# A change to a kernel

A Trainium2 kernel in raw Bass. Each change is traced through the code before it is run; then its result is given, and at the end why.

## The inputs

From the reference program:

~~~python
kernel_name = 'mk_adaln_attn_ffn_d2_seqx_r8_71c9fd'
~~~

The reference program's inputs, by name, type and shape:

~~~text
x: float32 [64, 32, 512]
itok_B_78_3631: int32 [64]
itok_B_0_4: int32 [64]
itok_B_6_15: int32 [64]
itok_B_0_7: int32 [64]
L0_cond_log_dt: float32 [32]
L0_cond_C: float32 [32, 64, 2]
L0_cond_log_A_real: float32 [32, 64]
L0_cond_A_imag: float32 [32, 64]
L0_cond_D: float32 [32]
L0_attn_wq: float32 [512, 6144]
L0_attn_wkv: float32 [512, 8256]
L0_attn_wo: float32 [4096, 512]
L0_cond2_weight: float32 [512, 512]
L0_cond2_bias: float32 [512]
L0_cond2_lora_A: float32 [5, 512, 32]
L0_cond2_lora_B: float32 [512, 32]
L0_ffn_w_gate: float32 [8, 170, 64]
L0_ffn_w_up: float32 [8, 170, 64]
L0_ffn_w_down: float32 [8, 64, 170]
L1_cond_base_weight: float32 [512, 512]
L1_cond_base_bias: float32 [512]
L1_cond_lora_A_w: float32 [32, 16, 512]
L1_cond_lora_B_w: float32 [32, 512, 16]
L1_attn_bv_q: float32 [4, 128]
L1_attn_bv_k: float32 [4, 128]
L1_attn_bv_v: float32 [4, 128]
L1_cond2_W: float32 [512, 512]
L1_cond2_Wr: float32 [8, 512]
L1_cond2_A: float32 [8, 16, 512]
L1_cond2_B: float32 [8, 512, 16]
L1_ffn_W_base: float32 [512, 512]
L1_ffn_b_base: float32 [512]
L1_ffn_W_router: float32 [8, 512]
L1_ffn_b_router: float32 [8]
L1_ffn_lora_A: float32 [8, 512, 16]
L1_ffn_lora_B: float32 [8, 16, 512]
~~~

## The kernel

This version passes the check below. Parts that the changes do not touch are left out, as marked.

~~~python
from contextlib import ExitStack
import numpy as np
import concourse.bass as bass
from concourse import mybir
F32 = mybir.dt.float32
F32R = mybir.dt.float32r
I32 = mybir.dt.int32
U32 = mybir.dt.uint32
ACT = mybir.ActivationFunctionType
ALU = mybir.AluOpType
AX_X = mybir.AxisListType.X
P = 128
BATCH, SEQ, DIM = 64, 32, 512
TOK = BATCH * SEQ
KC = DIM // P
TT = 512
NT = TOK // TT
SUBS = TT // P
BPT = TT // SEQ
HEADS, DH, DQ = 32, 128, 192
GH = 2
# ... lines 22 to 25 left out
NST = 64
LI, LJ = 16, 32
RROW = DIM + P
OCT, OH, OD = 8, 170, 64
HID = OCT * OH
HT = -(-HID // P)
# ... lines 32 to 35 left out
LAB, LR = 5, 32
# ... lines 37 to 40 left out
NE, ER = 8, 16
# ... lines 42 to 61 left out
def constant_table():
    p = np.arange(P)
    part = p // NST
# ... lines 65 to 67 left out
    quarter = np.zeros((P, 2 * LI + LJ))
# ... lines 69 to 93 left out
    at, n = {}, 0
    for name, a in fields.items():
        at[name] = (n, n + a.shape[1])
# ... lines 97 to 107 left out
def build_program(nc, t):
    _, CONST = constant_table()
    ctx = ExitStack()
    with ctx:
        def sb(stack, name, shape, dt=F32):
            return stack.enter_context(nc.sbuf_tensor(name, shape, dt))
        def sem(stack, name):
            return stack.enter_context(nc.semaphore(name))
        def overlaid(stack, name, shape):
            with nc.sbuf_tensor(f"{name}_f32", shape, F32) as plain:
                pass
            return plain, sb(stack, name, shape, F32R)
        resid = sb(ctx, "resid", [P, KC, TOK])
        consts = sb(ctx, "consts", [P, t["consts"].shape[1]])
        psum = ctx.enter_context(nc.psum_tensor("psum", [P, 8, TT], F32))
        kernel_rows = nc.dram_tensor("kernel_rows", [SEQ, RROW], F32, kind="Internal").ap()
        def const(name):
            a, b = CONST[name]
            return consts[:, a:b]
# ... lines 127 to 134 left out
            "rows": sb(ctx, "gather_rows", [P, BATCH // ABATCH], U32),
# ... lines 136 to 144 left out
        s4d_and_convolution(nc, t, sb, sem, const, consts, resid, psum, kernel_rows, later, hw, v_tok)
        attention(nc, t, sb, sem, overlaid, const, mm3, resid, psum, kept_raw, kept, hw, v_tok)
        attn.close()
        later["ranks_raw"], later["ranks"] = overlaid(ctx, "ranks", [P, 4, TT])
        octonion_ffn(nc, t, sb, sem, overlaid, const, mm3, resid, psum, kept_raw, kept, later)
        layer_one(nc, t, sb, sem, const, mm3, resid, psum, kept_raw, kept, later)
def wait_apart(engine, semaphore, value, passed):
    engine.wait_ge(semaphore, value)
    engine.sem_inc(passed, 1)
def chained(engine, semaphore):
    n = [0]
    def then(ins):
        n[0] += 1
        ins.then_inc(semaphore, 1)
        engine.wait_ge(semaphore, n[0])
    def tt(out, a, b, op):
        then(engine.tensor_tensor(out, a, b, op))
    def ts(out, a, s1, s2, op0, op1=None):
        then(engine.tensor_scalar(out, a, s1, s2, op0, *(() if op1 is None else (op1,))))
    def stt(out, a, s, b, op0, op1):
        then(engine.scalar_tensor_tensor(out=out, in0=a, scalar=s, in1=b, op0=op0, op1=op1))
    return then, tt, ts, stt
def exp_minus_1(then, tt, ts, stt, engine, x, em1, two_k, tmp):
    t0, t1, t2 = tmp
    ts(t0, x, 1.4426950408889634, MAGIC, ALU.mult, ALU.add)
    ts(t0, t0, MAGIC, None, ALU.subtract)
    stt(t1, t0, -LN2_HI, x, ALU.mult, ALU.add)
    stt(t1, t0, -LN2_LO, t1, ALU.mult, ALU.add)
    ts(t0, t0, 127.0, 8388608.0, ALU.add, ALU.mult)
    then(engine.tensor_copy(two_k.bitcast(I32), t0))
    ts(t2, t1, 1 / 40320.0, 1 / 5040.0, ALU.mult, ALU.add)
    tt(t2, t2, t1, ALU.mult)
    for c in (1 / 720.0, 1 / 120.0, 1 / 24.0, 1 / 6.0, 0.5, 1.0):
        stt(t2, t2, c, t1, ALU.add, ALU.mult)
    tt(t2, t2, two_k, ALU.mult)
    ts(t0, two_k, 1.0, None, ALU.subtract)
    tt(em1, t2, t0, ALU.add)
def s4d_and_convolution(nc, t, sb, sem, const, consts, resid, psum, kernel_rows, later, hw, v_tok):
# ... lines 183 to 196 stand in the diff
        mask = sb(ctx, "mask", [P, KC, BATCH])
        theta = sb(ctx, "theta", [P, SEQ, NW])
        turns = sb(ctx, "turns", [P, SEQ, NW])
        mag = sb(ctx, "mag", [P, SEQ, LI + LJ])
        left = sb(ctx, "left", [P, SEQ, LI])
        right = sb(ctx, "right", [P, SEQ, LJ])
# ... lines 203 to 216 stand in the diff
        HALFB = BATCH // 2
        y0 = v_tok[:].rearrange("p h t s n -> p (h t s n)").rearrange("p (c b s) -> p c b s", c=KC, s=SEQ)
        u_all = resid[:].rearrange("p c (b s) -> p c b s", s=SEQ)
        overlapping = bass.AP(tensor=kernel_rows.tensor, offset=0, ap=[[RROW, SEQ], [1, P], [1, DIM]])
        base = theta[:].rearrange("p h n -> p (h n)")[:, 0:3 * OCT * OH * OD // P].rearrange("p (w n) -> p w n", w=3)
        ids_i = sb(ctx, "ids_i", [P, ID_COLS], I32)
        ids = sb(ctx, "ids", [P, ID_COLS])
# ... lines 224 to 229 stand in the diff
            sp.dma_start(prm[:], t["s4d"]).then_inc(prm_in, 16)
            sp.dma_start(consts[:], t["consts"]).then_inc(const_in, 16)
# ... lines 232 to 282 stand in the diff
            ang, turn = sk[:, 7, :], sk[:, 2, :]
            then(dve.tensor_copy(ang[:, 0:SEQ], db))
            ts(ang[:, SEQ:], db, 0.5, None, ALU.mult)
            ts(turn, ang, 0.15915494309189535, MAGIC, ALU.mult, ALU.add)
            ts(turn, turn, MAGIC, None, ALU.subtract)
            for part in TWO_PI:
                stt(ang, turn, -part, ang, ALU.mult, ALU.add)
            ts(ang, ang, PI_IN, -PI_IN, ALU.min, ALU.max)
            dve.sem_inc(small_ready, 1)
# ... lines 292 to 354 stand in the diff
            dve.sem_inc(sums_ready, 1)
            ts(l1[:, 44:56], l1[:, 20:32], 0.0, 2.0, ALU.is_ge, ALU.mult)
            ts(l1[:, 44:56], l1[:, 44:56], 1.0, None, ALU.subtract)
            then(dve.tensor_copy(ids[:], ids_i[:]))
            for k in range(2):
                ts(later["label_mask"][:, k, :], ids[:, 0:BATCH], const("labeler")[:, k:k + 1], 0.5, ALU.is_equal, ALU.mult)
            rows_f = ids[:, BATCH:BATCH + BATCH // ABATCH]
            ts(rows_f, rows_f, 0.0, ADA - 1.0, ALU.max, ALU.min)
            ts(rows_f, rows_f, float(AR), const("adapter_rank"), ALU.mult, ALU.add)
            then(dve.tensor_copy(later["rows"][:], rows_f))
            lang = later["lang"][:]
# ... lines 366 to 373 stand in the diff
            ts(ffn[:, 16:19], ffn[:, 10:13], -0.5, None, ALU.mult)
# ... lines 375 to 466 stand in the diff
SUM_OF = {2: 0, 1: 1, 6: 2, 4: 3}
VCOLS = 2 * GH * DH
C2_LO = C2_COLS + KC * 2 * LR
def product_count(g, j):
    if j == 0 and isinstance(g, int) and g == 0:
        return 3
    return g * 7 + PROD_AT[j]
def product_bank(s, j):
    return (s * 7 + (-3, 0, 1, 2, 3, 5, 6)[j]) % 3
def mix_count(g, k):
    return g * 5 + (6 + k)
class HeadWeights:
    def __init__(self, stack, sb, sem, overlaid, kept_raw, kept):
        self.wh_raw, self.wh = overlaid(stack, "wh", [P, 8, 2, 2 * DH])
        self.raw = sb(stack, "raw", [P, 3, KC * 2 * DH])
        self.kept_raw, self.kept = kept_raw, kept
        self.raw_in = [sem(stack, f"raw_in{i}") for i in range(3)]
# ... lines 484 to 495 left out
    def part(self, kind, j, low, plain=False):
        if kind == "V":
            at = j * 2 * VCOLS + low * VCOLS
# ... lines 499 to 503 left out
    def high(self, act, it, kind, js, fresh=False):
        w = self.order(it, kind)
        a11, a12, a21, a22 = self.blocks(kind)
        for j in js:
# ... lines 508 to 515 left out
            act.activation(self.part(kind, j, 0), src, ACT.Copy).then_inc(self.hi_done, 1)
    def sums(self, pool, it, kind, ks, fresh=False):
        w, gp = self.order(it, kind), self.last_user(it, kind)
        a11, a12, a21, a22 = self.blocks(kind)
        s1, s2, s4, s3 = (self.part(kind, j, 1, True) for j in (2, 1, 6, 4))
        for k in ks:
            if k == 0:
# ... lines 523 to 526 left out
                pool.tensor_tensor(s1, a21, a22, ALU.add).then_inc(self.sum_done, 1)
            elif k == 1:
                pool.wait_ge(self.sum_done, w * 4 + 1)
                pool.tensor_tensor(s2, s1, a11, ALU.subtract).then_inc(self.sum_done, 1)
            elif k == 2:
                pool.wait_ge(self.sum_done, w * 4 + 2)
                pool.tensor_tensor(s4, a12, s2, ALU.subtract).then_inc(self.sum_done, 1)
            else:
                if not fresh and kind != "V":
                    pool.wait_ge(self.prod_done, product_count(gp, 4))
                pool.tensor_tensor(s3, a11, a21, ALU.subtract).then_inc(self.sum_done, 1)
    def low(self, pool, it, kind, js):
        w = self.order(it, kind)
        a11, a12, a21, a22 = self.blocks(kind)
        for j in js:
# ... lines 542 to 545 left out
            pool.tensor_tensor(self.part(kind, j, 1), src, self.part(kind, j, 0).bitcast(F32),
                               ALU.subtract).then_inc(self.lo_done, 1)
    def first_low(self, pool, it, kind, fresh=False):
# ... lines 549 to 551 left out
    def last_low(self, pool, it, kind, fresh=False):
# ... lines 553 to 558 left out
        before = {"H0": it * 35, "H1": it * 35 + 7, "H2": it * 35 + 28, "H3": it * 35 + 35}[kind]
# ... lines 560 to 563 left out
    def load_values(self, sp, t, it, q):
        for half, p in ((0, 2), (1, 0)):
            wait_apart(sp, self.lo_done, it * 35 + (21 + 7 * half), self.passed)
            sp.dma_start(self.raw[:, p, :], t["attn_w"][bass.ds(q * 2 + half, 1), :, VOFF:VOFF + KC * GH * DH]
                         .rearrange("g p n -> (g p) n")).then_inc(self.raw_in[p], 16)
def attention(nc, t, sb, sem, overlaid, const, mm3, resid, psum, kept_raw, kept, hw, v_tok):
    QUADS, HALFTOK = HEADS // 4, 2 * TT
    ctx = ExitStack()
    with ctx:
        wo_raw, wo = overlaid(ctx, "wo", [P, 2, GH * DIM])
        qk = sb(ctx, "qk", [P, 2, HALFTOK])
        u2, u3 = sb(ctx, "u2", [P, TT]), sb(ctx, "u3", [P, TT])
# ... lines 576 to 585 left out
        y0 = v_tok[:].rearrange("p h t s n -> p (h t s n)").rearrange("p (c n) -> p c n", c=KC)
# ... lines 587 to 621 left out
        def _(sp):
# ... lines 623 to 626 left out
            def body(it, pair, first=False, turn=False, turned=False, last=False):
                q = it - pair * QUADS
                hw.load_values(sp, t, it, q)
                if turned:
                    sp.wait_ge(y_ready, 14)
                    for c in range(KC):
                        sp.dma_start(resid[:, c, HALFTOK:], t["xT"][c * P:(c + 1) * P, HALFTOK:]).then_inc(x1_in, 16)
# ... lines 634 to 644 left out
            sp.sem_inc(o_in, 16)
            quads(sp, body)
        @block.gpsimd
        def _(pool):
            def out_low(ow):
                pool.wait_ge(wo_hi_done, ow + 1)
                pool.tensor_tensor(wo[:, 1, :], wo_raw[:, 1, :], wo[:, 0, :].bitcast(F32),
                                   ALU.subtract).then_inc(wo_ready, 1)
            def mix(it, s):
# ... lines 654 to 657 left out
                pool.tensor_tensor(u2[:], u2[:], p5, ALU.add).then_inc(c22_done, 1)
# ... lines 659 to 681 left out
            pool.sem_inc(wo_ready, 1)
            quads(pool, body)
            for i in range(4):
                pool.wait_ge(c2_hi_done, i + 1)
                at = slice(C2_LO + i * C2_PIECE, C2_LO + (i + 1) * C2_PIECE)
# ... lines 687 to 690 left out
        def _(act):
# ... lines 692 to 782 left out
            act.sem_inc(exp_done, 1)
            act.sem_inc(o_hi_done, 4)
            act.sem_inc(wo_hi_done, 1)
# ... lines 786 to 793 left out
        def _(dve):
# ... lines 795 to 814 left out
            def mix(it, s, k):
# ... lines 816 to 818 left out
                out, other = ((u2[:], p1), (destination(s, 0, 0), p1), (u3[:], u2[:]),
# ... lines 820 to 830 left out
                def then(ins):
                    n[0] += 1
                    ins.then_inc(soft_step, 1)
                    dve.wait_ge(soft_step, sm * NSOFT + n[0])
# ... lines 835 to 849 left out
            def soft_divide(sm):
                then = chain(sm, 2)
                total, inv = stat[:, 1, :], stat[:, 2, :]
# ... lines 853 to 867 left out
            def add_out(T, m, pair, tile):
                dve.wait_ge(out_done, T * KC + (m + 1))
                part = resid_at(pair, tile, m)
# ... lines 871 to 1150 left out
    pool.tensor_copy(now[:], later["rows"][:, bass.ds(tile * AGROUPS, AGROUPS)]).then_inc(later["rows_copied"], 1)
# ... lines 1152 to 1157 left out
def octonion_ffn(nc, t, sb, sem, overlaid, const, mm3, resid, psum, kept_raw, kept, later):
    ctx = ExitStack()
    with ctx:
# ... lines 1161 to 1187 left out
        A_OFF, B_OFF = KC * DIM, KC * DIM + KC * LAB * LR
# ... lines 1189 to 1202 left out
        with nc.Block() as block:
# ... lines 1204 to 1288 left out
            def _(dve):
# ... lines 1290 to 1303 left out
                def ternary(tile, k):
                    w = min(k, 2)
                    dve.wait_ge(tern_in[k], tile * 16 + 16)
                    dst = tern_dst(k, tile, up_raw, down_raw)
# ... lines 1308 to 1325 left out
                def hidden(tile, last):
# ... lines 1327 to 1338 left out
                    for m in range(KC):
                        dve.wait_ge(down_done, tile * KC + (m + 1))
                        part = cols(resid, m, tile)
# ... lines 1342 to 1362 left out
            def _(pe):
                pe.sem_inc(x_used, KC)
                pe.wait_ge(fifth_ready, 2)
                with pe.Fori(0, NT) as tile:
                    for c in range(KC):
                        pe.wait_ge(x_ready, tile * KC + (c + 1))
                        x = x_hi[:, c, :], x_lo[:, c, :]
                        mm = mm3(pe, psum[:, 0, :], c2(A_OFF + c * LAB * LR), x, c == 0, c == KC - 1)
                        if c == KC - 1:
                            mm.then_inc(rank_done, 1)
                        for i in range(2):
                            mm = pe.matmul(psum[0:2 * LR, 1, :], fifth_a[:, c * 2 * LR:(c + 1) * 2 * LR], x[i],
# ... lines 1375 to 1377 left out
                    for c in range(KC):
                        x = x_hi[:, c, :], x_lo[:, c, :]
                        for m in range(KC):
                            if c == 0:
                                pe.wait_ge(z_saved, tile * KC + (m + 1))
                            mm = mm3(pe, psum[:, 4 + m, :], c2(c * DIM + m * P), x, c == 0, False)
# ... lines 1384 to 1388 left out
                with pe.Fori(0, NT) as tile:
                    def gate_up(h):
# ... lines 1391 to 1393 left out
                        for c in range(KC):
                            if h == 0:
                                pe.wait_ge(z_ready, tile * KC + (c + 1))
                            for w in range(2):
# ... lines 1398 to 1400 left out
                                mm = pe.matmul(out, wt, cols(z, c, tile), start=False, stop=(c == KC - 1))
                        mm.then_inc(up_done, 1)
                    def down_product(h):
# ... lines 1404 to 1408 left out
                        for m in range(KC):
# ... lines 1410 to 1413 left out
                            mm = pe.matmul(psum[:, 4 + m, :], wt, h_lo[0:r, h % 3, :], start=False, stop=(h == HT - 1))
# ... lines 1415 to 1423 left out
def layer_one(nc, t, sb, sem, const, mm3, resid, psum, kept_raw, kept, later):
    NM = 2
    ctx = ExitStack()
    with ctx:
# ... lines 1428 to 1473 left out
        with nc.Block() as block:
# ... lines 1475 to 1484 left out
            def _(pool):
                def low_parts(tile):
                    for c in range(KC):
                        pool.wait_ge(x_hi_done, tile * 2 * KC + (c + 1))
                        pool.tensor_tensor(x_lo[:, c, :], mine(tile, c), x_hi[:, c, :].bitcast(F32),
                                           ALU.subtract).then_inc(x0_ready, 1)
                    pool.wait_ge(b_hi_done, tile + 1)
                    pool.tensor_tensor(b_lo[:], b_raw, b_hi[:].bitcast(F32), ALU.subtract).then_inc(b_ready, 1)
# ... lines 1493 to 1498 left out
                for k, (a, b) in enumerate(L1_PIECES[1:]):
                    pool.wait_ge(prep_step, k + 1)
                    pool.tensor_tensor(w_lo[:, a:b], w_raw[:, a:b], w_hi[:, a:b].bitcast(F32),
                                       ALU.subtract).then_inc(l1_pool_ready, 1)
# ... lines 1503 to 1512 left out
            def _(act):
# ... lines 1514 to 1519 left out
                def work(tile, first=False):
                    act.activation(probe[:], const("count")[:, 0:1], ACT.Sigmoid).then_inc(table_kept, 1)
# ... lines 1522 to 1563 left out
                for c in range(KC):
                    at = slice(c * DIM, (c + 1) * DIM)
                    act.activation(w_hi[:, at], w_raw[:, at], ACT.Copy).then_inc(l1_hi_done, 1)
# ... lines 1567 to 1576 left out
            def _(dve):
                def gate_chain(tile, first):
                    k = [0]
                    def then(*several):
                        for ins in several:
                            k[0] += 1
                            ins.then_inc(gate_step, 1)
                        dve.wait_ge(gate_step, tile * (NG + NS) + (first + k[0]))
# ... lines 1585 to 1591 left out
                def tt(then, out, a, b, op):
                    then(dve.tensor_tensor(out, a, b, op))
                def top2_gates(tile):
# ... lines 1595 to 1600 left out
                    dve.sem_inc(dve_passed, 1)
                    then(*[dve.max(top[:, s, :], lg[:, s, :]) for s in range(SUBS)])
                    dve.sem_inc(dve_passed, 1)
# ... lines 1604 to 1617 left out
                def sparsemax_gates(tile):
# ... lines 1619 to 1624 left out
                    dve.sem_inc(dve_passed, 1)
# ... lines 1626 to 1653 left out
                def x_low(tile, m):
                    dve.wait_ge(x_hi_done, tile * 2 * KC + (KC + m + 1))
                    dve.tensor_tensor(x_lo[:, m, :], mine(tile, m), x_hi[:, m, :].bitcast(F32),
                                      ALU.subtract).then_inc(x_ready, 1)
                dve.sem_inc(out_ready, KC)
                for c in range(KC):
                    at = slice(c * DIM, (c + 1) * DIM)
                    dve.wait_ge(l1_hi_done, c + 1)
                    dve.tensor_tensor(w_lo[:, at], w_raw[:, at], w_hi[:, at].bitcast(F32), ALU.subtract).then_inc(l1_ready, 1)
                def adapter_ranks(tile):
                    for g in range(AGROUPS):
                        dve.wait_ge(a_hi_done, tile * AGROUPS + (g + 1))
                        dve.tensor_tensor(a_lo[:, g, :], psum[:, g, :], a_hi[:, g, :].bitcast(F32),
                                          ALU.subtract).then_inc(a_ready, 1)
# ... lines 1668 to 1673 left out
                    dve.tensor_tensor(r_lo[:], rank, r_hi[:].bitcast(F32), ALU.subtract).then_inc(r_ready, 1)
                with dve.Fori(0, NT) as tile:
# ... lines 1676 to 1688 left out
                    for layer, gates_of in enumerate((top2_gates, sparsemax_gates)):
# ... lines 1690 to 1699 left out
                        dve.tensor_tensor(r_lo[:], rank, r_hi[:].bitcast(F32),
                                          ALU.subtract).then_inc(g_ready, 1)
                        for m in range(KC):
                            if layer == 0:
                                dve.wait_ge(c_hi_done, tile * KC + (m + 1))
                                dve.tensor_tensor(x_lo[:, m, :], psum[:, 4 + m, :], x_hi[:, m, :].bitcast(F32),
                                                  ALU.subtract).then_inc(c_ready, 1)
# ... lines 1707 to 1712 left out
            def _(pe):
                def xs(c):
                    return x_hi[:, c, :], x_lo[:, c, :]
                pe.sem_inc(x_used, KC)
                with pe.Fori(0, NT) as tile:
# ... lines 1718 to 1724 left out
                    GT = TT // AGROUPS
# ... lines 1726 to 1733 left out
                    for g in range(AGROUPS):
                        pe.wait_ge(a_ready, tile * AGROUPS + (g + 1))
                        cols = slice(g * GT, (g + 1) * GT)
                        for c in range(KC):
                            mm = mm3(pe, psum[:, 2, cols], (a_hi[:, g, c * P:(c + 1) * P], a_lo[:, g, c * P:(c + 1) * P]),
                                     (x_hi[:, c, cols], x_lo[:, c, cols]), c == 0, c == KC - 1)
                    mm.then_inc(rank_done, 1)
# ... lines 1741 to 1744 left out
                    for m in range(KC):
                        for g in range(AGROUPS):
                            cols = slice(g * GT, (g + 1) * GT)
                            mm = mm3(pe, psum[:, 4 + m, cols], (b_hi[:, g, m * P:(m + 1) * P], b_lo[:, g, m * P:(m + 1) * P]),
                                     (r_hi[:, cols], r_lo[:, cols]), False, g == AGROUPS - 1)
                        mm.then_inc(base_done, 1)
                    def turn_and_score(m):
# ... lines 1752 to 1759 left out
                        for i in range(SUBS):
                            cols = slice(i * P, (i + 1) * P)
                            mm = pe.matmul(psum[:, 2 + m % 2, cols], bound[:, m, cols], wide[:, m, cols], start=True, stop=True)
                        mm.then_inc(s_done, 1)
                    def attend(m):
                        pe.wait_ge(tok_done, tile * KC + (m + 1))
                        pe.wait_ge(att_done, tile * KC + (m + 1))
                        for i in range(SUBS):
                            cols = slice(i * P, (i + 1) * P)
                            mm = pe.matmul(psum[:, 4 + m, cols], tok[:, m, cols], att[:, m, cols], start=True, stop=True)
                        mm.then_inc(pv_done, 1)
# ... lines 1771 to 1776 left out
                    for layer, (W, A, B) in enumerate((("W2", "A2", "B2"), ("Wf", "Af", "Bf"))):
                        def expert_ranks_and_logits(c):
# ... lines 1779 to 1782 left out
                            mm = mm3(pe, psum[:, 1, :], wt(A, c * P), xs(c), c == 0, c == KC - 1)
                            if c == KC - 1:
                                mm.then_inc(h_done, 1)
                            for i in range(2):
                                mm = pe.matmul(psum[0:2 * NE, 3, :], routers[:, layer, c, :, :].rearrange("p a e -> p (a e)"), xs(c)[i],
                                               start=(c == 0 and i == 0), stop=(c == KC - 1 and i == 1))
                            if c == KC - 1:
                                mm.then_inc(rows_done, 1)
                        def base_products(first, last):
                            for c, m in [(n // KC, n % KC) for n in range(first, last)]:
                                mm = mm3(pe, psum[:, 4 + m, :], wt(W, c * DIM + m * P), xs(c), c == 0, False)
                                if layer == 1 and m == KC - 1:
                                    mm.then_inc(x_used, 1)
# ... lines 1796 to 1800 left out
                        for i in range(SUBS):
                            at = (layer * SUBS + i) * 2 * NE
# ... lines 1803 to 1807 left out
                        for i in range(SUBS):
                            tr = pe.transpose(psum[:, 2, i * P:(i + 1) * P], spread[:, i, :, :].rearrange("p e r -> p (e r)"),
                                              const("ident"))
                        tr.then_inc(gateT_done, 1)
                        base_products(GATES_AT, KC * KC)
                        pe.wait_ge(g_ready, tile * NM + (layer + 1))
                        for m in range(KC):
                            mm3(pe, psum[:, 4 + m, :], wt(B, m * P), (r_hi[:], r_lo[:]), False, True).then_inc(moe_done, 1)
def kernel(**inputs):
    import concourse.bacc as bacc
    from concourse.bass_utils import run_bass_kernel_spmd
    a = {k: np.asarray(v) for k, v in inputs.items()}
    f32 = np.float32
    def chunks(w, width=None):
        return w.reshape(KC, P, -1).transpose(1, 0, 2).reshape(P, -1)
    def flipped(w):
        return w.reshape(KC, P, -1)[:, ::-1].reshape(KC * P, -1)
    def both(w):
# ... lines 1826 to 1831 stand in the diff
                              both(C[..., 0]), both(C[..., 1])], 1)
    skip = np.zeros((LI, SEQ, LJ), f32)
    skip[LI - 1, :, LJ - 1] = a["L0_cond_D"]
    arrays["skip"] = skip.reshape(LI, -1)
    arrays["zeros"] = np.zeros((SEQ, P), f32)
    arrays["lengths"] = np.broadcast_to(a["itok_B_78_3631"].astype(np.int32), (P, BATCH))
    arrays["consts"] = constant_table()[0]
    wq = flipped(a["L0_attn_wq"].reshape(DIM, HEADS, DQ)[:, :, :DH].reshape(DIM, HEADS * DH))
    wkv = flipped(a["L0_attn_wkv"])
    wo = a["L0_attn_wo"].reshape(GROUPS, GH, DH, DIM)
    def grouped(w):
        return w.reshape(KC, P, GROUPS, GH * DH).transpose(2, 1, 0, 3).reshape(GROUPS, P, -1)
    arrays["attn_w"] = np.concatenate([
        grouped(wq), grouped(wkv[:, :HEADS * DH]), grouped(wkv[:, HEADS * DH:2 * HEADS * DH]),
        wo.transpose(0, 2, 1, 3).reshape(GROUPS, P, -1)], 2)
    lora_a = a["L0_cond2_lora_A"].transpose(1, 0, 2).reshape(DIM, LAB * LR)
    lora_b = np.tile(a["L0_cond2_lora_B"].T, (P // LR, 1))
    c2_w = np.concatenate([chunks(a["L0_cond2_weight"].T), chunks(lora_a), lora_b,
                           np.zeros((P, GW - C2_COLS), f32)], 1)
    arrays["attn_w"] = np.concatenate([arrays["attn_w"], c2_w[None]], 0)
# ... lines 1852 to 1892 left out
~~~

## The check

Each version is built for the chip and then run in the instruction-level simulator with its race detector on. The run must end, and the outputs must be finite and agree with the reference within bounds. A version can fail by a data race, a semaphore race, a deadlock, NaN or inf, wrong values, a read of memory that it has not written, or a refusal by the build. The simulator fills memory that was never written with NaN and refuses most reads of bytes that still belong to an earlier tile.

## Change 1, to the kernel above

~~~diff
--- before.py
+++ after.py
@@ -183,14 +183,16 @@
     ctx = ExitStack()
     with ctx:
         NW = 2 * LI + LJ
-        HALF = SEQ // 2
-        NB = 4
+        QUARTERS = 4
+        NB = SEQ // QUARTERS
+        XH, XSLOTS = 4, 4
         PB, NCB = TT // (KC * BATCH), 4
         prm = sb(ctx, "prm", [P, 5, SEQ])
         sk = sb(ctx, "sk", [P, 21, 2 * SEQ])
-        dt, ar = sk[:, 0, 0:SEQ], sk[:, 0, SEQ:]
+        dt, ar = prm[:, 0, :], prm[:, 1, :]
         ai, cr, ci = prm[:, 2, :], prm[:, 3, :], prm[:, 4, :]
         da, db, inv = sk[:, 5, 0:SEQ], sk[:, 6, 0:SEQ], sk[:, 18, 0:SEQ]
+        em1 = sk[:, 9, 0:SEQ]
         ctr, cti = sk[:, 19, 0:SEQ], sk[:, 20, 0:SEQ]
         lensi = sb(ctx, "lensi", [P, BATCH], I32)
         lens = sb(ctx, "lens", [P, BATCH])
@@ -203,14 +205,17 @@
         skip = sb(ctx, "skip", [LI, SEQ * LJ])
         rows = sb(ctx, "rows", [LI, SEQ * LJ])
         hankel = sb(ctx, "hankel", [P, NB, DIM])
+        xh = sb(ctx, "xh", [P, XSLOTS, XH, KC * BATCH])
         prm_in, params_in, x_in, const_in = (sem(ctx, n) for n in ("prm_in", "params_in", "x_in", "const_in"))
         step, pool_step = sem(ctx, "s4d_step"), sem(ctx, "pool_step")
-        small_ready, ct_ready = sem(ctx, "small_ready"), sem(ctx, "ct_ready")
+        small_ready, em1_ready = sem(ctx, "small_ready"), sem(ctx, "em1_ready")
+        mask_ready = sem(ctx, "mask_ready")
         trig_ready, trig_done = sem(ctx, "trig_ready"), sem(ctx, "trig_done")
         mag_ready, mag_done = sem(ctx, "mag_ready"), sem(ctx, "mag_done")
         factors_ready, kernels_done = sem(ctx, "factors_ready"), sem(ctx, "kernels_done")
         rows_ready, rows_stored = sem(ctx, "rows_ready"), sem(ctx, "rows_stored")
         hankel_in = [sem(ctx, f"hankel_in{i}") for i in range(NB)]
+        xh_in = [sem(ctx, f"xh_in{i}") for i in range(XSLOTS)]
         hankel_free = sem(ctx, "hankel_free")
         conv_done, bank_free = sem(ctx, "conv_done"), sem(ctx, "bank_free")
         y_first = sem(ctx, "y_first")
@@ -224,6 +229,9 @@
         ffn, l1 = later["ffn"], later["l1"]
         later_in = sem(ctx, "later_in")
         sums_ready, sums_done = sem(ctx, "sums_ready"), sem(ctx, "sums_done")
+        def kernel_bank(q):
+            bank, at = ((4, 0), (4, NB * LJ), (5, 0), (6, 0))[q]
+            return psum[0:LI, bank, at:at + NB * LJ]
         block = ctx.enter_context(nc.Block())
         @block.sync
         def _(sp):
@@ -232,51 +240,53 @@
             sp.dma_start(skip[:], t["skip"]).then_inc(params_in, 16)
             sp.dma_start(lensi[:], t["lengths"]).then_inc(params_in, 16)
             sp.dma_start(kernel_rows[:, DIM:RROW], t["zeros"]).then_inc(rows_stored, 16)
-            for c in range(KC):
-                sp.dma_start(resid[:, c, :], t["xT"][c * P:(c + 1) * P, :]).then_inc(x_in, 16)
+            def load_channels(n):
+                sp.dma_start(xh[:, n % XSLOTS, :, :], t["xS"][n].rearrange("p (h n) -> p h n", h=XH)).then_inc(xh_in[n % XSLOTS], 16)
+            for n in range(XSLOTS):
+                load_channels(n)
             for k in range(2):
                 hw.load_head(sp, t, 0, 0, k)
             sp.dma_start(ffn[:, 0:4], t["c2_bias"]).then_inc(later_in, 16)
             sp.dma_start(l1[:, 0:32], t["l1_small"]).then_inc(later_in, 16)
             sp.dma_start(l1[:, 56:64], t["router_bias"]).then_inc(later_in, 16)
             sp.dma_start(ids_i[:], t["ids"]).then_inc(later_in, 16)
-            def store_rows(half):
-                sp.wait_ge(rows_ready, half + 1)
-                sp.dma_start(kernel_rows[half * HALF:(half + 1) * HALF, 0:DIM].rearrange("h (i j) -> i h j", i=LI),
-                             rows[:, half * HALF * LJ:(half + 1) * HALF * LJ].rearrange("i (h j) -> i h j", h=HALF)
+            def store_rows(q):
+                sp.wait_ge(rows_ready, q + 1)
+                sp.dma_start(kernel_rows[q * NB:(q + 1) * NB, 0:DIM].rearrange("h (i j) -> i h j", i=LI),
+                             rows[:, q * NB * LJ:(q + 1) * NB * LJ].rearrange("i (h j) -> i h j", h=NB)
                              ).then_inc(rows_stored, 16)
             def load_hankel(h, b):
                 src = overlapping[bass.ds(h, 1), :, :].rearrange("h p n -> (h p) n")
                 sp.dma_start(hankel[:, b, :], src).then_inc(hankel_in[b], 16)
-            def load_four(it):
+            def load_quarter(q):
+                sp.wait_ge(rows_stored, 16 * (q + 2))
                 for b in range(NB):
-                    used = hankel_free if b % PB < PB - 1 else conv_done
-                    sp.wait_ge(used, (it - 1) * (NB // PB) + (b // PB + 1))
-                    load_hankel(it * NB + b, b)
+                    if q > 0:
+                        used = hankel_free if b % PB < PB - 1 else conv_done
+                        sp.wait_ge(used, (q - 1) * NCB + b // PB + 1)
+                    load_hankel(q * NB + b, b)
+                    if 0 < q < QUARTERS - 1 and b % XH == XH - 1:
+                        load_channels(2 * q + 2 + b // XH)
             store_rows(0)
-            sp.wait_ge(rows_stored, 32)
-            for b in range(NB):
-                load_hankel(b, b)
-            with sp.Fori(1, HALF // NB - 1) as it:
-                load_four(it)
-            sp.wait_ge(factors_ready, 2)
+            load_quarter(0)
+            for q in range(1, QUARTERS):
+                store_rows(q)
+                load_quarter(q)
+            for c in range(KC):
+                sp.dma_start(resid[:, c, 0:TOK // 2], t["xT"][c * P:(c + 1) * P, 0:TOK // 2]).then_inc(x_in, 16)
+            sp.wait_ge(factors_ready, QUARTERS)
             sp.dma_start(base, t["oct_base"]).then_inc(later_in, 16)
-            store_rows(1)
-            load_four(HALF // NB - 1)
-            sp.wait_ge(rows_stored, 48)
-            with sp.Fori(HALF // NB, SEQ // NB) as it:
-                load_four(it)
         @block.vector
         def _(dve):
             then, tt, ts, stt = chained(dve, step)
             def per_lag(a, n):
                 return a.unsqueeze(2).broadcast_to([P, a.shape[1], n])
-            def per_position(a, n=HALF):
+            def per_position(a, n=NB):
                 return a.unsqueeze(1).broadcast_to([P, n, a.shape[1]])
             dve.wait_ge(prm_in, 16)
             logs = prm[:, 0:2, :].rearrange("p a h -> p (a h)")
             exp_minus_1(then, tt, ts, stt, dve, logs, sk[:, 0, :], sk[:, 1, :], [sk[:, i, :] for i in (2, 3, 4)])
-            ts(sk[:, 0, :], sk[:, 0, :], 1.0, None, ALU.add)
+            ts(logs, sk[:, 0, :], 1.0, None, ALU.add)
             stt(da, ar, -1.0, dt, ALU.mult, ALU.mult)
             dve.sem_inc(small_ready, 1)
             tt(db, ai, dt, ALU.mult)
@@ -292,63 +302,93 @@
             dve.wait_ge(const_in, 16)
             tt(mag[:], per_lag(da, LI + LJ), per_position(const("lags")[:, LI:], SEQ), ALU.mult)
             dve.sem_inc(mag_ready, 1)
-            tt(sk[:, 3, 0:SEQ], ar, ar, ALU.mult)
-            tt(sk[:, 4, 0:SEQ], ai, ai, ALU.mult)
-            tt(sk[:, 3, 0:SEQ], sk[:, 3, 0:SEQ], sk[:, 4, 0:SEQ], ALU.add)
-            then(dve.reciprocal(inv, sk[:, 3, 0:SEQ]))
-            dve.sem_inc(small_ready, 1)
-            def tables(half, between=None):
-                part = slice(half * HALF, (half + 1) * HALF)
+            squares = sk[:, 3, :].rearrange("p (a h) -> p a h", a=2)
+            tt(squares, prm[:, 1:3, :], prm[:, 1:3, :], ALU.mult)
+            tt(squares[:, 0, :], squares[:, 0, :], squares[:, 1, :], ALU.add)
+            then(dve.reciprocal(inv, squares[:, 0, :]))
+            def quarter(q):
+                return slice(q * NB, (q + 1) * NB)
+            def tables(q):
+                part = quarter(q)
                 th, tn = theta[:, part, :], turns[:, part, :]
                 tt(th, per_lag(db[:, part], NW), per_position(const("lags")), ALU.mult)
                 stt(tn, th, 0.15915494309189535, per_position(const("turns")), ALU.mult, ALU.add)
-                if between:
-                    between()
                 ts(tn, tn, MAGIC, MAGIC, ALU.add, ALU.subtract)
                 for p in TWO_PI:
                     stt(th, tn, -p, th, ALU.mult, ALU.add)
                 tt(th, th, per_position(const("angles")), ALU.add)
                 ts(th, th, PI_IN, -PI_IN, ALU.min, ALU.max)
                 dve.sem_inc(trig_ready, 1)
-            def factors(half):
-                part = slice(half * HALF, (half + 1) * HALF)
-                dve.wait_ge(trig_done, half + 2)
+            def right_factor(q):
+                part = quarter(q)
+                dve.wait_ge(trig_done, q + 2)
                 tt(right[:, part, :], theta[:, part, 2 * LI:], mag[:, part, LI:], ALU.mult)
-                dve.wait_ge(ct_ready, 1)
+            def coefficients():
+                s1, s2 = sk[:, 8, 0:SEQ], sk[:, 8, SEQ:]
+                vers, e1, u2 = sk[:, 4, 0:SEQ], sk[:, 12, :], sk[:, 15, :]
+                e1r, e1i, ur, ui = e1[:, 0:SEQ], e1[:, SEQ:], u2[:, 0:SEQ], u2[:, SEQ:]
+                def crossed(a, b, at):
+                    out = sk[:, at:at + 2, :].rearrange("p a (b h) -> p a b h", b=2)
+                    tt(out, a.unsqueeze(2).broadcast_to([P, 2, 2, SEQ]), b.unsqueeze(1).broadcast_to([P, 2, 2, SEQ]), ALU.mult)
+                    return [out[:, i // 2, i % 2, :] for i in range(4)]
+                stt(vers, s2, -2.0, s2, ALU.mult, ALU.mult)
+                dve.wait_ge(em1_ready, 1)
+                stt(e1r, vers, 1.0, em1, ALU.add, ALU.mult)
+                tt(e1r, e1r, vers, ALU.add)
+                stt(e1i, em1, 1.0, s1, ALU.add, ALU.mult)
+                rr, ri, ir, ii = crossed(prm[:, 3:5, :], e1.rearrange("p (a h) -> p a h", a=2), 13)
+                tt(ur, rr, ii, ALU.subtract)
+                tt(ui, ri, ir, ALU.add)
+                rr, ri, ir, ii = crossed(u2.rearrange("p (a h) -> p a h", a=2), prm[:, 1:3, :], 16)
+                tt(ii, ii, rr, ALU.subtract)
+                tt(ri, ri, ir, ALU.add)
+                stt(ctr, ii, 2.0, inv, ALU.mult, ALU.mult)
+                stt(cti, ri, -2.0, inv, ALU.mult, ALU.mult)
+            def left_factor(q):
+                part = quarter(q)
                 lf, tn = left[:, part, :], turns[:, part, 0:LI]
                 tt(lf, theta[:, part, 0:LI], per_lag(ctr[:, part], LI), ALU.mult)
                 tt(tn, theta[:, part, LI:2 * LI], per_lag(cti[:, part], LI), ALU.mult)
                 tt(lf, lf, tn, ALU.add)
                 tt(lf, lf, mag[:, part, 0:LI], ALU.mult)
                 dve.sem_inc(factors_ready, 1)
-            def kernels(half):
-                dve.wait_ge(kernels_done, half + 1)
-                cols = slice(half * HALF * LJ, (half + 1) * HALF * LJ)
-                tt(rows[:, cols], psum[0:LI, 5 + half, :], skip[:, cols], ALU.add)
+            def kernels(q):
+                dve.wait_ge(kernels_done, q + 1)
+                cols = slice(q * NB * LJ, (q + 1) * NB * LJ)
+                tt(rows[:, cols], kernel_bank(q), skip[:, cols], ALU.add)
                 dve.sem_inc(rows_ready, 1)
-            def mask_turn(it):
-                for k in range(NCB):
-                    dve.wait_ge(conv_done, it * NCB + (k + 1))
-                    at = bass.ds(it * (PB * NCB) + k * PB, PB)
-                    y = psum[:, k, :].rearrange("p (s c b) -> p s c b", s=PB, c=KC)
-                    for half, (dst, sem_done) in enumerate(((y0[:, :, :, at], y_first),
-                                                            (u_all[:, :, HALFB:, at], bank_free))):
-                        b = slice(half * HALFB, (half + 1) * HALFB)
-                        dve.tensor_tensor(dst.rearrange("p c b s -> p s c b"), y[:, :, :, b],
-                                          mask[:, :, b].unsqueeze(1).broadcast_to([P, PB, KC, HALFB]),
-                                          ALU.mult).then_inc(sem_done, 1)
+            def mask_turn(q, k):
+                dve.wait_ge(conv_done, q * NCB + (k + 1))
+                at = slice(q * NB + k * PB, q * NB + (k + 1) * PB)
+                y = psum[:, k, :].rearrange("p (s c b) -> p s c b", s=PB, c=KC)
+                for half, (dst, sem_done) in enumerate(((y0[:, :, :, at], y_first),
+                                                        (u_all[:, :, HALFB:, at], bank_free))):
+                    b = slice(half * HALFB, (half + 1) * HALFB)
+                    dve.tensor_tensor(dst.rearrange("p c b s -> p s c b"), y[:, :, :, b],
+                                      mask[:, :, b].unsqueeze(1).broadcast_to([P, PB, KC, HALFB]),
+                                      ALU.mult).then_inc(sem_done, 1)
+            dve.sem_inc(bank_free, NCB)
             tables(0)
             dve.wait_ge(mag_done, 1)
-            factors(0)
-            dve.sem_inc(bank_free, NCB)
+            right_factor(0)
+            coefficients()
+            left_factor(0)
             dve.wait_ge(params_in, 32)
-            tables(1, between=lambda: kernels(0))
-            factors(1)
-            then(dve.tensor_copy(lens[:], lensi[:]))
-            for c in range(KC):
-                ts(mask[:, c, :], lens[:], const("feature")[:, c:c + 1], None, ALU.is_gt)
-            mask_turn(0)
-            kernels(1)
+            kernels(0)
+            for q in range(1, QUARTERS):
+                tables(q)
+                if q == 1:
+                    dve.wait_ge(mask_ready, KC)
+                else:
+                    mask_turn(q - 2, 2)
+                    mask_turn(q - 2, 3)
+                right_factor(q)
+                left_factor(q)
+                mask_turn(q - 1, 0)
+                kernels(q)
+                mask_turn(q - 1, 1)
+            mask_turn(QUARTERS - 2, 2)
+            mask_turn(QUARTERS - 2, 3)
             dve.wait_ge(later_in, 16 * 5)
             then(dve.tensor_reduce(ffn[:, 4:7], base, AX_X, ALU.add, apply_absolute_value=True))
             stt(l1[:, 32:44], l1[:, 20:32], -1.0, l1[:, 20:32], ALU.mult, ALU.max)
@@ -366,8 +406,8 @@
             tt(lang, ids[:, BATCH + BATCH // ABATCH:].unsqueeze(2).broadcast_to([P, TOK // P, NE]),
                const("iota").unsqueeze(1).broadcast_to([P, TOK // P, NE]), ALU.is_equal)
             ts(lang, lang, 5.0, None, ALU.mult)
-            with dve.Fori(1, SEQ // (PB * NCB) - 1) as it:
-                mask_turn(it)
+            for k in range(NCB - 1):
+                mask_turn(QUARTERS - 1, k)
             dve.wait_ge(sums_done, 2)
             ts(ffn[:, 10:13], psum[:, 4, 0:3], 1.0 / float(OCT * OH * OD), None, ALU.mult)
             ts(ffn[:, 13:16], ffn[:, 10:13], 0.5, None, ALU.mult)
@@ -375,92 +415,74 @@
             stt(l1[:, 32:44], psum[:, 4, 4:16], 1.0 / P, l1[:, 44:56], ALU.mult, ALU.mult)
             tt(l1[:, 8:12], l1[:, 32:36], l1[:, 36:40], ALU.mult)
             then(dve.tensor_copy(l1[:, 12:16], l1[:, 40:44]))
-            mask_turn(SEQ // (PB * NCB) - 1)
+            mask_turn(QUARTERS - 1, NCB - 1)
+            dve.wait_ge(x_in, 16 * KC)
         @block.scalar
         def _(act):
             act.wait_ge(small_ready, 2)
             act.activation(sk[:, 8, :], sk[:, 7, :], ACT.Sin).then_inc(trig_done, 1)
             act.wait_ge(mag_ready, 1)
             act.activation(mag[:], mag[:], ACT.Exp).then_inc(mag_done, 1)
-            def sines(half):
-                part = slice(half * HALF, (half + 1) * HALF)
-                act.wait_ge(trig_ready, half + 1)
+            def sines(q):
+                part = slice(q * NB, (q + 1) * NB)
+                act.wait_ge(trig_ready, q + 1)
                 act.activation(theta[:, part, :], theta[:, part, :], ACT.Sin).then_inc(trig_done, 1)
-            sines(0)
-            sines(1)
+            for q in range(QUARTERS):
+                sines(q)
             hw.high(act, 0, "H0", range(7), fresh=True)
         @block.gpsimd
         def _(pool):
             then, tt, ts, _ = chained(pool, pool_step)
+            spare = sk[:, 17, 0:SEQ]
             def stt(out, a, scalar, other, op0, op1):
-                ts(b, a, scalar, None, op0)
-                tt(out, b, other, op1)
+                ts(spare, a, scalar, None, op0)
+                tt(out, spare, other, op1)
             pool.wait_ge(small_ready, 1)
-            em1, vers, e1r, e1i, cosb, ur, ui, a, b = (sk[:, i, 0:SEQ] for i in range(9, 18))
-            exp_minus_1(then, tt, ts, stt, pool, da, em1, vers, [e1r, e1i, cosb])
-            pool.wait_ge(trig_done, 1)
-            s1, s2 = sk[:, 8, 0:SEQ], sk[:, 8, SEQ:]
-            tt(vers, s2, s2, ALU.mult)
-            ts(vers, vers, -2.0, None, ALU.mult)
-            ts(cosb, vers, 1.0, None, ALU.add)
-            tt(e1r, em1, cosb, ALU.mult)
-            tt(e1r, e1r, vers, ALU.add)
-            ts(e1i, em1, 1.0, None, ALU.add)
-            tt(e1i, e1i, s1, ALU.mult)
-            tt(ur, cr, e1r, ALU.mult)
-            tt(a, ci, e1i, ALU.mult)
-            tt(ur, ur, a, ALU.subtract)
-            tt(ui, cr, e1i, ALU.mult)
-            tt(a, ci, e1r, ALU.mult)
-            tt(ui, ui, a, ALU.add)
-            pool.wait_ge(small_ready, 3)
-            tt(a, ui, ai, ALU.mult)
-            tt(b, ur, ar, ALU.mult)
-            tt(a, a, b, ALU.subtract)
-            tt(a, a, inv, ALU.mult)
-            ts(ctr, a, 2.0, None, ALU.mult)
-            tt(a, ur, ai, ALU.mult)
-            tt(b, ui, ar, ALU.mult)
-            tt(a, a, b, ALU.add)
-            tt(a, a, inv, ALU.mult)
-            ts(cti, a, -2.0, None, ALU.mult)
-            pool.sem_inc(ct_ready, 1)
+            exp_minus_1(then, tt, ts, stt, pool, da, em1, sk[:, 10, 0:SEQ], [sk[:, i, 0:SEQ] for i in (11, 12, 13)])
+            pool.sem_inc(em1_ready, 1)
+            pool.wait_ge(const_in, 16)
+            pool.wait_ge(params_in, 32)
+            then(pool.tensor_copy(lens[:], lensi[:]))
+            for c in range(KC):
+                pool.tensor_scalar(mask[:, c, :], lens[:], const("feature")[:, c:c + 1], None, ALU.is_gt).then_inc(mask_ready, 1)
             pool.sem_inc(hw.lo_done, 21)
             hw.first_low(pool, 0, "H0", fresh=True)
             hw.last_low(pool, 0, "H0", fresh=True)
         @block.tensor
         def _(pe):
-            def kernels(half):
-                pe.wait_ge(factors_ready, half + 1)
-                for h in range(HALF):
-                    mm = pe.matmul(psum[0:LI, 5 + half, h * LJ:(h + 1) * LJ], left[:, half * HALF + h, :],
-                                   right[:, half * HALF + h, :], start=True, stop=True)
+            def kernels(q):
+                pe.wait_ge(factors_ready, q + 1)
+                for h in range(NB):
+                    mm = pe.matmul(kernel_bank(q)[:, h * LJ:(h + 1) * LJ], left[:, q * NB + h, :],
+                                   right[:, q * NB + h, :], start=True, stop=True)
                 mm.then_inc(kernels_done, 1)
-            def convolve(it):
-                for k in range(NCB):
-                    pe.wait_ge(bank_free, it * NCB + (k + 1))
-                    for s in range(PB):
-                        h = k * PB + s
-                        pe.wait_ge(hankel_in[h % NB], it * (16 * PB * NCB // NB) + 16 * (h // NB + 1))
-                        for d in range(KC):
-                            n = KC - d
-                            u = resid[:].rearrange("p c (b s) -> p c b s", s=SEQ)[:, 0:n, :, bass.ds(it * (PB * NCB) + h, 1)]
-                            a = (s * KC + d) * BATCH
-                            mm = pe.matmul(psum[:, k, a:a + n * BATCH], hankel[:, h % NB, (KC - 1 - d) * P:(KC - d) * P],
-                                           u.rearrange("p c b s -> p c (b s)"), start=(d == 0), stop=(d == KC - 1))
-                        if s < PB - 1:
-                            mm.then_inc(hankel_free, 1)
-                    mm.then_inc(conv_done, 1)
+            def convolve(q, k):
+                pe.wait_ge(bank_free, q * NCB + (k + 1))
+                for s in range(PB):
+                    h = k * PB + s
+                    n = (q * NB + h) // XH
+                    pe.wait_ge(xh_in[n % XSLOTS], 16 * (n // XSLOTS + 1))
+                    pe.wait_ge(hankel_in[h], 16 * (q + 1))
+                    for d in range(KC):
+                        a = (s * KC + d) * BATCH
+                        mm = pe.matmul(psum[:, k, a:a + (KC - d) * BATCH], hankel[:, h, (KC - 1 - d) * P:(KC - d) * P],
+                                       xh[:, n % XSLOTS, h % XH, 0:(KC - d) * BATCH], start=(d == 0), stop=(d == KC - 1))
+                    if s < PB - 1:
+                        mm.then_inc(hankel_free, 1)
+                mm.then_inc(conv_done, 1)
             kernels(0)
-            pe.wait_ge(x_in, 16 * KC)
-            convolve(0)
-            kernels(1)
-            with pe.Fori(1, SEQ // (PB * NCB) - 1) as it:
-                convolve(it)
+            for q in range(QUARTERS):
+                convolve(q, 0)
+                convolve(q, 1)
+                if q < QUARTERS - 1:
+                    kernels(q + 1)
+                convolve(q, 2)
+                if q < QUARTERS - 1:
+                    convolve(q, 3)
             pe.wait_ge(sums_ready, 1)
             pe.matmul(psum[:, 4, 0:3], const("ones"), ffn[:, 4:7], start=True, stop=True).then_inc(sums_done, 1)
             pe.matmul(psum[:, 4, 4:16], const("ones"), l1[:, 32:44], start=True, stop=True).then_inc(sums_done, 1)
-            convolve(SEQ // (PB * NCB) - 1)
+            convolve(QUARTERS - 1, NCB - 1)
 PROD = {"P1": 0, "P6": 1, "P5": 2, "P2": 3, "P7": 4, "P4": 5, "P3": 6}
 SETS = 6
 PROD_AT = (1, 4, 5, 6, 7, 9, 10)
@@ -1826,6 +1848,7 @@
         return np.concatenate([w.T, w.T], 0)
     arrays = {}
     arrays["xT"] = a["x"].reshape(TOK, DIM).T
+    arrays["xS"] = a["x"].reshape(BATCH, SEQ // 4, 4, KC, P).transpose(1, 4, 2, 3, 0).reshape(SEQ // 4, P, -1)
     log_dt = np.broadcast_to(a["L0_cond_log_dt"], (P, SEQ))
     C = a["L0_cond_C"]
     arrays["s4d"] = np.stack([log_dt, both(a["L0_cond_log_A_real"]), both(a["L0_cond_A_imag"]),
~~~

### Trace

1. Diff, in order.
 - Setup: QUARTERS=4, NB=8, PB=2, NCB=4. `dt, ar` move to `prm`, `em1` becomes `sk[:, 9]`. `hankel` has 8 slots, `xh` is [P,4,4,256]. New semaphores are `em1_ready`, `mask_ready`, `xh_in[4]` and, with NB at 8, four more of `hankel_in`; `ct_ready` goes.
 - `kernel_bank`: banks 4 (two halves), 5 and 6.
 - sp: loads `xS` groups, stores rows and loads Hankel matrices per quarter, then `xT` for tokens 0:1024, then `base`.
 - vector: quarter tables, coefficients taken over from gpsimd, a new `mask_turn` order, and a final `x_in` wait.
 - scalar: four sines.
 - gpsimd: only exp, `lens` and `mask` ahead of the unchanged head-weight calls.
 - tensor: unrolled `convolve(q, k)` reading `xh`.
 - Host: array `xS`.

2. Parameters. `logs` is rows 0:2 of `prm`. `exp_minus_1` reads it, then `ts(logs, sk[:, 0, :], 1.0, None, ALU.add)` overwrites it with the exponentials, so `dt` and `ar` are right before `stt(da, ar, -1.0, dt, ...)`. `prm[:, 1:3]` is (ar, ai) and `prm[:, 3:5]` is (cr, ci). Rows 2 to 4 of `prm` stay as loaded.

3. Do the `sk` rows collide between gpsimd and vector? gpsimd writes 9, 10, 11, 12, 13 and 17. Before `em1_ready`, vector writes 0 to 7, 18 and, through `vers`, 4. Vector touches 12 (`e1`), 13 to 14, 15 (`u2`) and 16 to 17 only after `dve.wait_ge(em1_ready, 1)`. The increment follows chained waits on every gpsimd instruction, so each has completed. Row 8 comes from the first Sin. `coefficients()` runs after `right_factor(0)` waited `trig_done` 2, and only scalar increments that. Disjoint or ordered.

4. Coefficient algebra. `crossed` gives out[i,j] = a[i]*b[j]. First call: cr·e1r, cr·e1i, ci·e1r, ci·e1i, so ur = rr−ii and ui = ri+ir, as before. Second call: ur·ar, ur·ai, ui·ar, ui·ai. Then ii−rr = ui·ai − ur·ar, times 2·inv, is `ctr`; ri+ir times −2·inv is `cti`. Both match the removed lines. e1r = (vers+1)·em1 + vers and e1i = (em1+1)·s1 match too. Operands are [P,2,2,32], three free dims, the same rank as the `mask_turn` operands. All of them start at partition 0.

5. `small_ready` now reaches only 2. The waits on it are gpsimd ≥1 and scalar ≥2; the wait for 3 was removed with its block. No orphan remains.

6. Quarter tables: `per_lag(db[:, part], NW)` is [P,8,64] and `per_position` defaults to n=8; `mag` passes SEQ. Scalar works in place on quarter q after `trig_ready` q+1. Vector reads it after `trig_done` q+2 (the small Sin counts one). Vector then writes other quarters only.

7. Kernel banks. q=0 is bank 4 columns 0:256, q=1 bank 4 columns 256:512. Could tensor write bank 4 for q=1 while vector reads q=0? The Trainium skill's PSUM page calls that pair in one bank and quadrant a collision even at disjoint columns. Tensor's `kernels(1)` waits `factors_ready` 2. Vector raises that in `left_factor(1)`, after `kernels(0)`, whose `tt` is chained to completion. Ordered. The sum matmuls into bank 4 wait `sums_ready`, after vector's `kernels(1)`. Clearing has_written bits there harms nothing, because each matmul starts its own group.

8. Row stores. `rows_stored`: zeros 16, quarter 0 makes 32, quarter 1 makes 48. `load_quarter(q)` waits 16(q+2), the full sum issued so far, and store q+1 is issued after that wait, so partial counts cannot pass it. `overlapping` reads row offsets 0 to 638 of 640, within one row, with zeros stored past 512.

9. Hankel slots. q=0 loads without a wait, since the slots are fresh. q=1, b=0 waits `hankel_free` 1, raised by convolve(0,0) s=0; b=1 waits `conv_done` 1; b=7 waits `conv_done` 4. q=3, b=6 waits `hankel_free` 2·4+3+1=12; b=7 waits `conv_done` 12. Tensor waits `hankel_in[h]` at 16(q+1), one load per slot per quarter. The next load follows a signal that tensor raises past its earlier wait, so no foreign increment meets that wait.

10. `xh` slots. n=4 (slot 0) is issued at q=1, b=3 after `conv_done` 2; slot 0 held h 0..3, read by convolve(0,0) and (0,1). n=5 follows `conv_done` 4. At q=2, n=6 follows `conv_done` 6 and n=7 follows 8; slots 2 and 3 were read in quarter 1. Tensor waits 16(n//4+1), so 32 for n=4..7. Each slot has its own semaphore. All 8 groups are loaded before use.

11. Layout. `xS` is transposed to [s-group, p, s within 4, c, b], flattened to 1024. `xh[..., 0:(KC-d)*BATCH]` is c-major then b, as the old `p c b s` read gave. For h=5, q=1: n=13//4=3, h%4=1, position 13. Correct. The `convolve` output columns are unchanged. Host lines 1852 to 1892, where arrays become tensors, are left out.

12. Does `resid` hold what it did? Before, x stood in tokens 0:1024, with the result in the upper half. Now `xT[..., 0:TOK // 2]` fills 0:1024 and `u_all[:, :, HALFB:, at]` fills 1024 upward; they are disjoint. Vector waits `x_in` 64 before leaving the block.

13. Deadlock walk. Vector q=1: `left_factor(1)`, `mask_turn(0,0)` on `conv_done` 1, then `kernels(1)`, for which tensor must finish convolve(0,1); `bank_free` starts at 4, so it can. q=2: `mask_turn(0,2)` and (0,3) need only quarter 0; `mask_turn(1,0)` needs convolve(1,0) with `bank_free` 5, given by `mask_turn(0,0)`. `kernels(2)` needs convolve(1,1) with `bank_free` 6, given by `mask_turn(0,1)`. q=3 repeats with 9 and 10, given by (1,0) and (1,1). Last: convolve(2,3) needs 12, given by (1,3). sp then passes `conv_done` 12 and `factors_ready` 4, and loads `base`, taking `later_in` to 80. Tensor does convolve(3,0..2) with 13..15 from (2,0..2), then waits `sums_ready`, which vector raises before `mask_turn(3,0)`. convolve(3,3) needs 16, given by (2,3). Nothing cycles, and `mask_turn` order matches the `bank_free` counts.

14. `base` overlays theta columns 0:2040. `factors_ready` 4 follows the last theta read by vector, and tensor reads only `left` and `right`.

15. Mask. gpsimd waits `const_in` and `params_in` 32, copies `lens` with a chained wait, then runs four `tensor_scalar` is_gt. Vector waits `mask_ready` 4 before its first `mask_turn`. No PSUM operand is on gpsimd. The Trainium skill does not say that gpsimd lacks comparisons.

16. Space: growth is 8 KiB for `hankel` and 16 KiB for `xh`. The stage's own buffers come to about 76 KiB, beside `resid` at 32, head weights at 28 and `v_tok` at about 16. `kept` and the `later` buffers are left out, so the total cannot be formed; the visible part leaves ample room.

17. Weighing: no fault found. The riskiest new access is the `xh` reload of slot 0 at q=1, closed by the `conv_done` wait of b=3 just before `load_channels`. What doubt remains lies in unseen space and the host's tensor declarations. The forecast is a pass.

Verdict before the run: it passes the check (chance of passing: 87 in 100).

### Result

The version passed the check.

## Why change 1 passed

A near version failed with a data race:

~~~text
RaceCondition: Single-core race (core 0)
WRITE(sk) without proper synchronization with prior op READ(sk) which is Pool instruction #29, but this WRITE is only synchronized with Pool instructions through #4.
Prior Instruction I-544 :  PL TensorScalarPtr wait:S[pool_step]>=23 out=[dt.float32@sk_set+704:[[1344, 128], [1, 32]]] in=[dt.float32@sk_set+640:[[1344, 128], [1, 32]], 1] op0=AluOpType.subtract reverse0=False op1=AluOpType.bypass reverse1=False apply_transpose=False is_tensor_scalar_addr=False is_scalar_tensor_tensor=False is_tensor_tensor_scan=False negate_second_output=False  update:S[pool_step]++1
[cut]
~~~

From that version to this one:

~~~diff
--- before.py
+++ after.py
@@ -326,5 +326,5 @@
             def coefficients():
                 s1, s2 = sk[:, 8, 0:SEQ], sk[:, 8, SEQ:]
-                vers, e1, u2 = sk[:, 10, 0:SEQ], sk[:, 12, :], sk[:, 15, :]
+                vers, e1, u2 = sk[:, 4, 0:SEQ], sk[:, 12, :], sk[:, 15, :]
                 e1r, e1i, ur, ui = e1[:, 0:SEQ], e1[:, SEQ:], u2[:, 0:SEQ], u2[:, SEQ:]
                 def crossed(a, b, at):
~~~

The fragile place is row 10 of `sk`. On gpsimd, `exp_minus_1` takes `sk[:, 10, 0:SEQ]` as `two_k`. On vector, `stt(vers, s2, -2.0, s2, ALU.mult, ALU.mult)` is issued before `dve.wait_ge(em1_ready, 1)`, so nothing orders that write after gpsimd's exponential. Vector's earlier waits are on DMAs, on its own steps, and on `mag_done` and `trig_done`, which scalar raises; none is on a semaphore that gpsimd raises.

The passing version names `sk[:, 4, 0:SEQ]` as `vers`. Row 4 was vector's own scratch in its first `exp_minus_1`, each instruction of which was followed by a wait. Of `sk`, gpsimd writes rows 9, 10, 11, 12, 13 and 17 only, and besides these reads only row 5 (`da`), which vector wrote before raising `small_ready`. The rows that collide, 12, 13 and 17, are written by vector after the wait for `em1_ready`.

In the near version `vers` was row 10. The message gives an input at `sk_set+640` and an output at `sk_set+704`; with 64 elements a row these are rows 10 and 11. That is `ts(t0, two_k, 1.0, None, ALU.subtract)`, the 24th chained gpsimd step, which fits its wait for 23. The message does not print the writer; it is the `vers` instruction, the only use of the changed name as an output and the only write to row 10 outside gpsimd.

The rule comes from the skill's overview page: engines run in parallel and unsynchronised access to the same memory is a hazard. The checker's message applies it.

Before the change gpsimd computed `vers` itself, after its own exponential, with chained waits.

The trace in hindsight. The forecast was right. Step 3 decided it: it lists gpsimd's rows as "9, 10, 11, 12, 13 and 17" and vector's early rows as "0 to 7, 18 and, through `vers`, 4", which recounts correctly and is the disjointness that the near version broke. The closing step named the `xh` reload as riskiest instead; that order also holds, but the near run points to `sk`. Step 16 rested on left-out buffers and step 11 on unseen host declarations; the pass settles that the kernel builds and that its inputs arrive correctly. Step 15 left open whether gpsimd takes `is_gt`; the simulator accepted it, and no run on a chip is shown.

To carry over. When a computation moves to another engine but keeps named scratch rows, list the rows each engine touches before the handoff wait. A write placed ahead of that wait needs a row that the other engine does not use, unless another wait orders the two.
